# Perceiver layers: cross-attention, delta-rule recurrence, self-attention and two expert feed-forward blocks

A Trainium2 kernel in raw Bass, and a series of changes to it. Each change is traced through the code, then its result is given.

The kernel runs a stack of stages on activations `X` in SBUF, with one instruction stream per engine and hand-written semaphore waits between them. In the delta-rule stage Vector runs eight trips of eight steps, keeps a ring of eight `state` buffers and counts its own instructions in `tok`, while Pool multiplies each state by a query and folds the products into `O`, counted in `q_read` and `o_part`. In the first expert stage the Tensor engine writes gate and up products to PSUM banks 0 to 3 and `down` results to banks 4 and 5, and Vector adds them into `X` with `weigh`. The semaphores `h0_done`, `d_ready` and `y0_taken` order these two engines. Some semaphores start at one through an early `sem_inc`, and the thresholds on them include that offset.

## The inputs

The reference program's inputs, by name, type and shape:

~~~text
x: float32 [8, 64, 256]
ctx_1024: float32 [8, 1601, 256]
fside_1xSxS2_0: float32 [1, 64, 1601]
L0_xattn_W1: float32 [256, 256]
L0_xattn_b1: float32 [256]
L0_xattn_W2: float32 [256, 256]
L0_xattn_b2: float32 [256]
L0_attn_Wq: float32 [256, 256]
L0_attn_Wk: float32 [256, 256]
L0_attn_Wv: float32 [256, 256]
L0_attn_Wb: float32 [16, 256]
L0_attn_Wo: float32 [256, 256]
L0_attn_conv_q: float32 [256, 4]
L0_attn_conv_k: float32 [256, 4]
L0_attn_conv_v: float32 [256, 4]
L0_attn_o_norm_w: float32 [16]
L0_ffn_gate_w: float32 [16, 256]
L0_ffn_expert_bias: float32 [16]
L0_ffn_w_gate: float32 [16, 256, 256]
L0_ffn_w_up: float32 [16, 256, 256]
L0_ffn_w_down: float32 [16, 256, 256]
L0_ffn_shared_gate_w: float32 [256, 256]
L0_ffn_shared_up_w: float32 [256, 256]
L0_ffn_shared_down_w: float32 [256, 256]
L1_xattn_w_sim: float32 [768]
L1_xattn_b_sim: float32 [1]
L1_xattn_W_qv: float32 [1024, 256]
L1_xattn_b_qv: float32 [256]
L1_attn_Wq: float32 [256, 256]
L1_attn_bq: float32 [256]
L1_attn_Wk: float32 [256, 256]
L1_attn_bk: float32 [256]
L1_attn_Wv: float32 [256, 256]
L1_attn_bv: float32 [256]
L1_attn_Wo: float32 [256, 256]
L1_attn_bo: float32 [256]
L1_ffn_Wr: float32 [8, 256]
L1_ffn_br: float32 [8]
L1_ffn_W1: float32 [8, 1024, 256]
L1_ffn_b1: float32 [8, 1024]
L1_ffn_W2: float32 [8, 256, 1024]
L1_ffn_b2: float32 [8, 256]
~~~

## The kernel

This version passes the check below. Parts that the changes do not touch are left out, as marked.

~~~python
from contextlib import ExitStack
import concourse.bass as bass
from concourse import mybir
F32 = mybir.dt.float32
ALU = mybir.AluOpType
ACT = mybir.ActivationFunctionType
AX = mybir.AxisListType
P = 128
B, S, D = 8, 64, 256
T = B * S
NT = T // P
DC = D // P
KEYS = 1601
KT = -(-KEYS // P)
BANK = 512
KB4 = -(-KEYS // BANK)
H, HD = 16, 16
HC = H // DC
TAPS = 4
E0 = 16
E1, F1 = 8, 1024
FC = F1 // P
ROUTE = 2.826
SCALE = D ** -0.5
UNROLL = 8
GROUP = 4
STEPS = 6
CUT = -1.0e30
W1T, W2T, W2N, W1N, AK, AV, AQ, AO, SQ, SK, SV, SO = range(12)
C_B1, C_B2, C_CONV, C_ON, C_S1, C_S2, C_S3, C_BQ, C_BK, C_F1 = 0, 2, 4, 28, 30, 32, 34, 36, 38, 40
NCOLS = C_F1 + E1 * FC
R_QV, R_BV, R_BO, R_EB, R_BR, R_SIM = 0, 256, 512, 768, 784, 792
NROWS = 793
N_BETA, N_GATE, N_ROUTE, NNARROW = 0, 16, 32, 40
def keys_of(j, width):
    return min(KEYS, (j + 1) * width) - j * width
def perceiver(nc, x_in, ctx_n, ctx_t, mask_in, w_small, cols_in, rows_in, narrow_in, wqv_in,
              w_ffn0, w_ffn1, b2_in, out, stages):
    with ExitStack() as ctx:
        def sb(name, shape):
            return ctx.enter_context(nc.sbuf_tensor(name, shape, F32))
        def sem(name):
            return ctx.enter_context(nc.semaphore(name))
        X = sb("X", [P, NT, D])
        XN = sb("XN", [P, NT, D])
        XT = sb("XT", [P, DC, T])
        W = sb("W", [P, 12, DC, D])
# ... lines 48 to 60 left out
        CTX_T = sb("CTX_T", [P, 2, 2, DC, KEYS])
        CTX_N = sb("CTX_N", [P, 2, 2, KT, D])
        ps = ctx.enter_context(nc.psum_tensor("ps", [P, 8, BANK], F32))
        psf = ps[:].rearrange("p b n -> p (b n)")
        scratch = nc.dram_tensor("scratch", [4, B, D, S], F32, kind="Internal").ap()
        scratch_beta = nc.dram_tensor("scratch_beta", [B, H, S], F32, kind="Internal").ap()
        def cut(at, *shape):
            n = 1
            for m in shape:
                n *= m
            v = big[:, at:at + n]
            if len(shape) == 2:
                v = v.rearrange("p (a b) -> p a b", a=shape[0])
            elif len(shape) == 3:
                v = v.rearrange("p (a b c) -> p a b c", a=shape[0], b=shape[1])
            return v
# ... lines 77 to 79 left out
        QT = cut(8132, DC, T)
        HA, HB = cut(9156, DC, T), cut(10180, DC, T)
        F3, F4 = cut(9156, DC, T), cut(10180, DC, T)
        HQT = cut(11204, DC, T)
        OT = cut(11204, DC, P)
# ... lines 85 to 93 left out
        WQV = cut(4804, 2 * NT, D)
        battv = batt.rearrange("p (a b) -> p a b", a=2)
        Y = [[cut(1024 * z + 512 * m, B, S) for m in range(DC)] for z in range(3)]
        raw = [cut(3072 + 1024 * z, HD, S) for z in range(3)]
        KN = cut(6144, S + 1, HD)
        KB = cut(7184, S + 1, HD)
        VB = cut(8224, S + 1, HD)
        QN = cut(9264, S, HD)
# ... lines 102 to 111 left out
        O = cut(0, HD, S)
        OS = cut(1024, HD, S)
# ... lines 114 to 117 left out
        G = cut(6144, DC, T)
        HT = [cut(7168, DC, T), cut(8192, DC, T)]
# ... lines 120 to 123 left out
        KM = [cut(0, HC, T), cut(4096, HC, T)]
        QTT = cut(8192, DC, T)
        PA = [cut(9216, H, S), cut(10240, H, S)]
        PAT = [cut(11264, HC, P), cut(12288, HC, P)]
        ON = cut(13312, D)
        OAT = cut(13568, DC, P)
        am, asum = cut(13824, H), cut(13840, H)
        bkm = cut(13856, HC)
        XD = cut(11264, DC, B, 2 * S)
        VM = CTX_N[:].rearrange("p a b c k -> p (a b c k)")[:, 0:B * H * HD].rearrange(
            "p (b h m) -> p b h m", b=B, h=HC)
        HF = cut(0, FC, T)
# ... lines 136 to 179 left out
        def w_of(n, c, m):
            return W[:, n, c, m * P:(m + 1) * P]
        def bcast(v, shape):
            return v.rearrange("p (n o) -> p n o", o=1).to_broadcast(shape)
        def bcast_mid(v, shape):
            return v.rearrange("p (o n) -> p o n", o=1).to_broadcast(shape)
        @block.sync
        def _(sp):
            sp.dma_start(X[:], x_in).then_inc(ld_x, 16)
            sp.dma_start(W[:, 0:4], w_small[:, 0:4]).then_inc(ld_w, 16)
            sp.dma_start(cols[:], cols_in).then_inc(ld_w, 16)
            for r in range(2):
                sp.dma_start(CTX_T[:, r], ctx_t[r]).then_inc(ld_ct[r], 16)
# ... lines 193 to 196 left out
            def context(n):
                r = n % 2
                sp.wait_ge(sc_ready, KB4 * (n - 1))
                sp.dma_start(CTX_T[:, r], ctx_t[n % NT]).then_inc(ld_ct[r], 16)
                sp.wait_ge(pv_ready, n - 1)
                sp.dma_start(CTX_N[:, r], ctx_n[n % NT]).then_inc(ld_cn[r], 16)
# ... lines 203 to 210 left out
            if stages > 1:
# ... lines 212 to 230 left out
                for m in range(DC):
                    sp.dma_start(OTr[:, m].rearrange("p (b t) -> p b t", b=B),
                                 scratch[3, :, m * P:(m + 1) * P, :].rearrange("b c t -> c b t")).then_inc(o_in, 16)
            if stages > 2:
                sp.wait_ge(xa_done, 2)
                for r in range(4):
                    sp.dma_start(W0[r], w_ffn0[r]).then_inc(ld_w0[r], 16)
                with sp.Fori(1, E0 // 4) as g:
                    for r in range(4):
                        sp.wait_ge(d_ready, 8 * g + 2 * r - 6)
                        sp.dma_start(W0[r], w_ffn0[bass.ds(4 * g + r, 1)].rearrange(
                            "e p a b c -> p (e a) b c")).then_inc(ld_w0[r], 16)
                sp.wait_ge(d_ready, 2 * (E0 - 3))
                sp.dma_start(W0[0], w_ffn0[E0]).then_inc(ld_w0[0], 16)
            if stages > 3:
                sp.wait_ge(xa_done, 3)
# ... lines 247 to 264 left out
        def _(pool):
            n = [0]
            def chain(ins):
                n[0] += 1
                ins.then_inc(pol, 1)
                pool.wait_ge(pol, n[0])
            pool.memset(eps5[:], 1e-5).then_inc(consts, 1)
            pool.memset(eps6[:], 1e-6).then_inc(consts, 1)
            chain(pool.memset(ident[:], 0.0))
            pool.affine_select(out=ident[:], in_=ident[:], compare_op=ALU.not_equal, fill=1.0, base=0,
                               pattern=[[-1, P]], channel_multiplier=1).then_inc(consts, 1)
            chain(pool.memset(headmask[:], 1.0))
            chain(pool.affine_select(out=headmask[:], in_=headmask[:], compare_op=ALU.is_ge, fill=0.0, base=0,
                                     pattern=[[-HD, HC]], channel_multiplier=1))
            pool.affine_select(out=headmask[:], in_=headmask[:], compare_op=ALU.is_ge, fill=0.0, base=HD - 1,
                               pattern=[[HD, HC]], channel_multiplier=-1).then_inc(consts, 1)
            pool.iota(index[:], pattern=[[0, NT], [1, E1]], base=-E1, channel_multiplier=0,
                      allow_small_or_imprecise_dtypes=True).then_inc(consts, 1)
            if stages > 1:
                pool.wait_ge(q_done, 1)
                pool.sem_inc(q_read, 1)
                pool.sem_inc(o_part, 1)
                with pool.Fori(0, S // UNROLL) as g:
                    for half in range(UNROLL // GROUP):
                        part = g * 10 + (5 * half + 1)
                        pool.wait_ge(o_part, part)
                        for r in range(GROUP):
                            t = UNROLL * g + GROUP * half + r
                            pool.wait_ge(tok, STEPS * t + 7)
                            pool.tensor_tensor(qS[:, HD * r:HD * (r + 1)], state[GROUP * half + r],
                                               QN[:, bass.ds(t, 1)].to_broadcast([P, HD, HD]),
                                               ALU.mult).then_inc(q_read, 1)
                        pool.wait_ge(q_read, UNROLL * g + (GROUP * (half + 1) + 1))
                        pool.tensor_tensor(tr8, qS[:, :, 0:8], qS[:, :, 8:16], ALU.add).then_inc(o_part, 1)
                        pool.wait_ge(o_part, part + 1)
                        pool.tensor_tensor(tr4, tr8[:, :, 0:4], tr8[:, :, 4:8], ALU.add).then_inc(o_part, 1)
                        pool.wait_ge(o_part, part + 2)
                        pool.tensor_tensor(tr2, tr4[:, :, 0:2], tr4[:, :, 2:4], ALU.add).then_inc(o_part, 1)
                        pool.wait_ge(o_part, part + 3)
                        pair = tr2.rearrange("p (t m) d -> p t m d", t=GROUP)
                        pool.tensor_tensor(O[:, :, bass.ds(UNROLL * g + GROUP * half, GROUP)].rearrange("p m t -> p t m"),
                                           pair[:, :, :, 0], pair[:, :, :, 1], ALU.add).then_inc(o_part, 2)
            if stages > 4:
                pool.wait_ge(ln_xt, 10)
                for c in range(DC):
                    pool.tensor_copy(XD[:, c].rearrange("p b (o z) -> p b o z", o=2),
                                     XT[:, c].rearrange("p (b o z) -> p b o z", b=B, o=1).to_broadcast(
                                         [P, B, 2, S])).then_inc(xd_ready, 1)
        @block.scalar
        def _(act):
            n = [0]
            def chain(ins):
                n[0] += 1
                ins.then_inc(sca, 1)
                act.wait_ge(sca, n[0])
            act.wait_ge(consts, 2)
            def norm(k):
                act.wait_ge(ln_stat, k + 1)
                act.activation(std[:], mv[:, :, 1], ACT.Sqrt, bias=eps5[:]).then_inc(ln_std, 1)
                act.wait_ge(ln_tr, 2 * k + 1)
                act.activation(XT[:, 0], ps[:, 6], ACT.Copy).then_inc(ln_xt, 1)
            def cross(s):
                def exp(p):
                    n = NT * s + p
                    act.wait_ge(mx_ready, n + 1)
                    act.activation(prob[p % 2], prob[p % 2], ACT.Exp, bias=nmx[:, p:p + 1],
                                   accum_out=den[:, p:p + 1]).then_inc(ex_ready, 1)
                exp(0)
                for p in range(NT):
# ... lines 334 to 350 left out
                    if s == 0:
                        if p:
                            act.wait_ge(on_ready, p)
                        act.activation(OT, ps[:, 6, 0:D].rearrange("p (c q) -> p c q", c=DC),
                                       ACT.Copy).then_inc(ot_ready, 1)
                    else:
                        act.activation(HQT[:, :, P * p:P * (p + 1)],
                                       ps[:, 6, 0:D].rearrange("p (c q) -> p c q", c=DC),
# ... lines 359 to 362 left out
            act.wait_ge(ld_w, 32)
            for k, (dst, bias, scale) in enumerate(((HA, C_B1, 1.0), (HB, C_B2, 1.0), (HA, None, 1.0), (QT, None, SCALE))):
                act.wait_ge(pj_ready, 2 * k + 1)
                if bias is None:
                    act.activation(dst[:, 0], ps[:, 2 * (k % 2)], ACT.Copy, scale=scale).then_inc(pj_a, 1)
                else:
                    act.activation(dst[:, 0], ps[:, 2 * (k % 2)], ACT.Identity,
                                   bias=cols[:, bias:bias + 1]).then_inc(pj_a, 1)
            cross(0)
            if stages > 1:
# ... lines 373 to 375 left out
                for k in range(6):
# ... lines 377 to 379 left out
                    act.activation(Y[z][m], ps[:, k].rearrange("p (b t) -> p b t", b=B), ACT.Copy,
                                   scale=cols[:, c:c + 1]).then_inc(first_tap, 1)
                for k in range(6):
                    z, m = divmod(k, 2)
# ... lines 384 to 390 left out
            if stages > 2:
                norm(2)
                act.wait_ge(gt_ready, 1)
                act.activation(sg, ps[:, 4, 0:NT * E0].rearrange("p (a b) -> p a b", a=NT), ACT.Sigmoid).then_inc(gt_act, 1)
                def silu(count, m):
                    act.wait_ge(gu_ready, count)
                    act.activation(G[:, m], ps[:, 2 * m], ACT.Silu).then_inc(silu0, 1)
# ... lines 398 to 400 left out
            if stages > 3:
                norm(3)
                cross(1)
                act.wait_ge(small_v, 1)
                act.activation(batt[0:NT], batt[0:NT], ACT.Exp).then_inc(small_a, 1)
            if stages > 4:
                norm(4)
                for m in range(DC):
                    act.wait_ge(qk_ready, m + 1)
                    act.activation(QTT[:, m], ps[:, m], ACT.Identity,
                                   bias=cols[:, C_BQ + m:C_BQ + m + 1]).then_inc(q_taken, 1)
                act.wait_ge(small_v, 2)
                act.wait_ge(qk_ready, DC + 1)
                for h in range(HC):
# ... lines 415 to 424 left out
            if stages > 5:
                norm(5)
                act.wait_ge(route_done, 2)
                with act.Fori(0, E1) as e:
                    for f in range(0, FC, 2):
                        act.wait_ge(f_ready, FC * e + f + 1)
                        act.activation(HF[:, f], ps[:, f % 4], ACT.Relu,
                                       bias=cols[:, bass.ds(FC * e + (C_F1 + f), 1)]).then_inc(relu_a, 1)
        @block.vector
        def _(dve):
            n = [0]
            def chain(ins):
                n[0] += 1
                ins.then_inc(vec, 1)
                dve.wait_ge(vec, n[0])
            def norm(k):
                for i in range(NT):
                    dve.bn_stats(stats[:, i], X[:, i]).then_inc(vec, 1)
                    n[0] += 1
                dve.wait_ge(vec, n[0])
                for i in range(NT):
                    last = dve.bn_aggr(mv[:, i], stats[:, i])
                last.then_inc(ln_stat, 1)
                dve.wait_ge(ln_std, k + 1)
                chain(dve.reciprocal(std[:], std[:]))
                for i in range(NT):
                    dve.tensor_scalar(XN[:, i], X[:, i], mv[:, i, 0:1], std[:, i:i + 1], ALU.subtract,
                                      ALU.mult).then_inc(ln_xn, 1)
                dve.wait_ge(ln_tr, 2 * k + 2)
                dve.tensor_copy(XT[:, 1], ps[:, 7]).then_inc(ln_xt, 1)
            def cross(s):
                def scores(p):
                    k = NT * s + p
                    for j in range(KB4):
# ... lines 459 to 464 left out
                        else:
                            dve.tensor_scalar(prob[p % 2][:, at], ps[:, j, 0:w], crow[:, p:p + 1], None,
                                              ALU.add).then_inc(sc_taken, 1)
                    dve.wait_ge(sc_taken, KB4 * (k + 1))
                    chain(dve.reduce_max(mx[:, p:p + 1], prob[p % 2], axis=AX.X))
                    dve.tensor_scalar(nmx[:, p:p + 1], mx[:, p:p + 1], -1.0, None, ALU.mult).then_inc(mx_ready, 1)
                def share(p):
                    dve.wait_ge(ex_ready, NT * s + p + 1)
                    chain(dve.reciprocal(rec[:, p:p + 1], den[:, p:p + 1]))
                    dve.tensor_scalar(prob[p % 2], prob[p % 2], rec[:, p:p + 1], None, ALU.mult).then_inc(nrm_ready, 1)
                scores(0)
                if s:
                    share(0)
                for p in range(NT):
# ... lines 479 to 482 left out
                    if s == 0:
                        dve.wait_ge(on_ready, p + 1)
                        chain(dve.reciprocal(rec[:, p:p + 1], den[:, p:p + 1]))
                        chain(dve.scalar_tensor_tensor(X[:, p], ps[:, 7, 0:D], rec[:, p:p + 1], X[:, p],
                                                       ALU.mult, ALU.add))
                        dve.sem_inc(on_taken, 1)
            dve.wait_ge(ld_x, 16)
            norm(0)
            dve.wait_ge(ld_w, 32)
            for k, (dst, bias) in enumerate(((HA, C_B1), (HB, C_B2), (HA, None), (QT, None))):
                dve.wait_ge(pj_ready, 2 * k + 2)
                if bias is None:
                    dve.tensor_scalar(dst[:, 1], ps[:, 2 * (k % 2) + 1], SCALE if k == 3 else 1.0, None,
                                      ALU.mult).then_inc(pj_v, 1)
                else:
                    dve.tensor_scalar(dst[:, 1], ps[:, 2 * (k % 2) + 1], cols[:, bias + 1:bias + 2], None,
                                      ALU.add).then_inc(pj_v, 1)
            dve.wait_ge(cr_ready, 1)
            chain(dve.tensor_scalar(crow, ps[:, 7, 0:NT], SCALE, None, ALU.mult))
            dve.wait_ge(ld_mask, 32)
            cross(0)
            dve.sem_inc(xa_done, 1)
            if stages > 1:
                norm(1)
                dve.wait_ge(ld_rest, 48)
                for k in range(6):
# ... lines 509 to 512 left out
                    for back in range(1, TAPS):
                        ins = dve.scalar_tensor_tensor(Y[z][m][:, :, back:S], pre[:, :, 0:S - back],
                                                       cols[:, c + TAPS - 1 - back:c + TAPS - back],
                                                       Y[z][m][:, :, back:S], ALU.mult, ALU.add)
                        if back < TAPS - 1:
                            chain(ins)
                        else:
                            ins.then_inc(conv_done, 1)
                dve.wait_ge(y_in[0], 16)
# ... lines 522 to 530 left out
                dve.wait_ge(dl_a, 1)
                chain(dve.tensor_scalar(nk, nk, 1e-6, None, ALU.max))
                chain(dve.reciprocal(nk, nk))
                chain(dve.tensor_tensor(KN[:, 0:S].rearrange("p t d -> p d t"), raw[0],
                                        bcast_mid(nk, [P, HD, S]), ALU.mult))
                chain(dve.tensor_tensor(KB[:, 0:S], KN[:, 0:S], bcast(beta, [P, S, HD]), ALU.mult))
                dve.wait_ge(y_in[2], 16)
                chain(dve.tensor_tensor(sq, raw[2], raw[2], ALU.mult))
                dve.reduce_sum(ss, sq.rearrange("p d t -> p t d"), axis=AX.X).then_inc(dl_v, 1)
                dve.wait_ge(dl_a, 2)
                chain(dve.tensor_scalar(nk, nk, 1e-6, None, ALU.max))
                chain(dve.reciprocal(nk, nk))
                chain(dve.tensor_scalar(nk, nk, HD ** -0.5, None, ALU.mult))
                dve.tensor_tensor(QN.rearrange("p t d -> p d t"), raw[2],
                                  bcast_mid(nk, [P, HD, S]), ALU.mult).then_inc(q_done, 1)
                dve.wait_ge(q_done, 1)
                sqt = sq.rearrange("p d t -> p (d t)").rearrange("p (t d) -> p t d", d=HD)
                chain(dve.tensor_tensor(sqt[:, 0:S - 1], KB[:, 1:S], KN[:, 0:S - 1], ALU.mult))
                chain(dve.reduce_sum(nega[:, 1:S], sqt[:, 0:S - 1], axis=AX.X))
                chain(dve.tensor_scalar(nega[:, 1:S], nega[:, 1:S], -1.0, None, ALU.mult))
                dve.memset(state[UNROLL - 1], 0.0).then_inc(tok, 2)
                dve.wait_ge(tok, 2)
                dve.tensor_copy(uu[0], VB[:, 0]).then_inc(tok, 1)
                with dve.Fori(0, S // UNROLL) as g:
                    for r in range(UNROLL):
                        t = UNROLL * g + r
                        base = (STEPS * UNROLL) * g + STEPS * r + 3
                        old, new = state[(r - 1) % UNROLL], state[r]
                        u, unext = uu[r % 2], uu[(r + 1) % 2]
                        dve.wait_ge(tok, base - 2)
                        dve.tensor_tensor(kS, old, KB[:, bass.ds(t + 1, 1)].to_broadcast([P, HD, HD]),
                                          ALU.mult).then_inc(tok, 1)
                        dve.wait_ge(tok, base)
                        dve.tensor_tensor(outer, bcast(u, [P, HD, HD]),
                                          KN[:, bass.ds(t, 1)].to_broadcast([P, HD, HD]), ALU.mult).then_inc(tok, 1)
                        dve.wait_ge(tok, base + 1)
                        dve.reduce_sum(rsum, kS, axis=AX.X).then_inc(tok, 1)
                        if r == 0:
                            dve.wait_ge(q_read, UNROLL * g + 1)
                        dve.wait_ge(tok, base + 2)
                        dve.tensor_tensor(new, old, outer, ALU.add).then_inc(tok, 1)
                        dve.wait_ge(tok, base + 3)
                        dve.tensor_tensor(wv, VB[:, bass.ds(t + 1, 1)].rearrange("p o m -> p (o m)"), rsum,
                                          ALU.subtract).then_inc(tok, 1)
                        dve.wait_ge(tok, base + 5)
                        dve.scalar_tensor_tensor(unext, u, nega[:, bass.ds(t + 1, 1)], wv, ALU.mult,
                                                 ALU.add).then_inc(tok, 1)
                dve.wait_ge(o_part, 10 * (S // UNROLL) + 1)
                chain(dve.tensor_tensor(OS, O, O, ALU.mult))
                dve.reduce_sum(ss, OS.rearrange("p m t -> p t m"), axis=AX.X).then_inc(dl_v, 1)
                dve.wait_ge(dl_a, 3)
                chain(dve.reciprocal(nk, nk))
                dve.tensor_tensor(O, O, bcast_mid(nk, [P, HD, S]), ALU.mult).then_inc(o_ready, 1)
                for m in range(DC):
                    dve.wait_ge(o_in, 32)
                    chain(dve.tensor_scalar(OTr[:, m], OTr[:, m], cols[:, C_ON:C_ON + 1], None, ALU.mult))
                dve.sem_inc(o_ready, 1)
                for i in range(NT):
                    dve.wait_ge(ap_ready, 8 + i)
                    chain(dve.tensor_tensor(X[:, i], ps[:, i, 0:D], X[:, i], ALU.add))
                dve.sem_inc(xa_done, 1)
            if stages > 2:
                norm(2)
                dve.wait_ge(gt_act, 1)
                chain(dve.tensor_tensor(sel, sg, bcast_mid(rows[:, R_EB:R_EB + E0], [P, NT, E0]), ALU.add))
                for i in range(NT):
                    chain(dve.max(top8[:, i], sel[:, i]))
                    chain(dve.match_replace(rep[:, i], top8[:, i], sel[:, i], CUT))
                chain(dve.tensor_tensor(rep, sel, rep, ALU.not_equal))
                chain(dve.tensor_tensor(cw[:, :, 0:E0], sg, rep, ALU.mult))
                chain(dve.reduce_sum(csum, cw[:, :, 0:E0], axis=AX.X))
                chain(dve.reciprocal(csum, csum))
                chain(dve.tensor_scalar(csum, csum, ROUTE, None, ALU.mult))
                chain(dve.tensor_tensor(cw[:, :, 0:E0], cw[:, :, 0:E0], bcast(csum, [P, NT, E0]), ALU.mult))
                chain(dve.memset(cw[:, :, E0:E0 + 1], 1.0))
                def gated(count, m, buf):
                    dve.wait_ge(silu0, count)
                    dve.tensor_tensor(HT[buf][:, m], ps[:, 2 * m + 1], G[:, m], ALU.mult).then_inc(h0_done, 1)
                def weigh(e, two_e):
                    for i in range(NT):
                        if i % 2 == 0:
                            dve.wait_ge(d_ready, two_e + i // 2 + 1)
                        w = cw[:, i, bass.ds(e, 1)] if not isinstance(e, int) else cw[:, i, e:e + 1]
                        dve.scalar_tensor_tensor(X[:, i], ps[:, 4 + i // 2, D * (i % 2):D * (i % 2 + 1)], w, X[:, i],
                                                 ALU.mult, ALU.add).then_inc(y0_taken, 1)
                for m in range(DC):
                    gated(m + 1, m, 0)
                dve.sem_inc(y0_taken, 1)
                with dve.Fori(0, E0 // 4) as g:
                    for r in range(4):
                        e = 4 * g + r
                        for m in range(DC):
                            gated(8 * g + 2 * r + 2 + m + 1, m, (r + 1) % 2)
                        dve.wait_ge(y0_taken, 16 * g + (4 * r + 1))
                        weigh(e, 8 * g + 2 * r)
                dve.wait_ge(y0_taken, 4 * E0 + 1)
                weigh(E0, 2 * E0)
                dve.wait_ge(y0_taken, 4 * (E0 + 1) + 1)
                dve.sem_inc(xa_done, 1)
            if stages > 3:
                norm(3)
                dve.wait_ge(ln_xt, 8)
                for c in range(DC):
                    dve.tensor_scalar(QT[:, c], XT[:, c], cols[:, C_S3 + c:C_S3 + c + 1],
                                      cols[:, C_S2 + c:C_S2 + c + 1], ALU.mult, ALU.add).then_inc(pj_v, 1)
                dve.wait_ge(cr_ready, 2)
                chain(dve.tensor_scalar(crow, ps[:, 7, 0:NT], rows[:, R_SIM:R_SIM + 1], None, ALU.add))
                cross(1)
                for i in range(NT):
                    chain(dve.tensor_tensor(X[:, i], X[:, i], rows[:, R_QV:R_QV + D], ALU.add))
                dve.wait_ge(small_pe, 1)
                pm = ps[0:NT, 7, 0:P].rearrange("p (a b) -> p a b", a=2)
                chain(dve.reduce_max(bsum[0:NT], pm, axis=AX.X))
                dve.tensor_tensor(battv[0:NT], pm, bcast(bsum[0:NT], [NT, 2, S]), ALU.subtract).then_inc(small_v, 1)
                dve.wait_ge(small_a, 2)
                chain(dve.reduce_sum(bsum[0:NT], battv[0:NT], axis=AX.X))
                chain(dve.reciprocal(bsum[0:NT], bsum[0:NT]))
                chain(dve.tensor_tensor(battv[0:NT], battv[0:NT], bcast(bsum[0:NT], [NT, 2, S]), ALU.mult))
                chain(dve.memset(bmask, 0.0))
                dve.sem_inc(mx_ready, 1)
                dve.wait_ge(small_pe, 2)
                for half in range(2):
                    q = slice(S * half, S * (half + 1))
                    chain(dve.tensor_copy(bmask[q, :, half], ps[q, 7, 128:128 + NT]))
                dve.sem_inc(mx_ready, 1)
                dve.wait_ge(small_pe, 3)
                chain(dve.tensor_copy(hcb, ps[:, 7, 256:256 + DC * B].rearrange("p (a b) -> p a b", a=DC)))
                dve.wait_ge(ot_ready, 2 * NT)
                for c in range(DC):
                    chain(dve.tensor_tensor(F3[:, c], XT[:, c], HQT[:, c], ALU.mult))
                    chain(dve.tensor_tensor(F4[:, c].rearrange("p (b t) -> p b t", b=B),
                                            XT[:, c].rearrange("p (b t) -> p b t", b=B),
                                            bcast(hcb[:, c], [P, B, S]), ALU.mult))
                dve.sem_inc(mx_ready, 1)
                for i in range(NT):
                    dve.wait_ge(small_pe, 4 + i)
                    chain(dve.tensor_tensor(X[:, i], ps[:, i, 0:D], X[:, i], ALU.add))
                dve.sem_inc(xa_done, 1)
            if stages > 4:
                norm(4)
                chain(dve.tensor_scalar(bkm, headmask[:], cols[:, C_BK:C_BK + 1], None, ALU.mult))
                dve.sem_inc(small_v, 1)
                for i in range(NT):
                    chain(dve.tensor_tensor(X[:, i], X[:, i], rows[:, R_BO:R_BO + D], ALU.add))
                chain(dve.memset(VM, 0.0))
                dve.wait_ge(qk_ready, DC + 2)
                for h in range(HC):
                    dve.tensor_scalar(KM[1][:, h], ps[:, 3], cols[:, C_BK + 1:C_BK + 2],
                                      headmask[:, h:h + 1], ALU.add, ALU.mult).then_inc(k_v, 1)
                for b in range(B):
                    dve.wait_ge(v_ready, b + 1)
                    for half in range(2):
                        q = slice(S * half, S * (half + 1))
                        src = ps[q, 4 + b % 4, 0:D].rearrange("p (j h m) -> p j h m", h=2, m=HD)[:, :, half]
                        bias = rows[q, R_BV:R_BV + D].rearrange("p (j h m) -> p j h m", h=2, m=HD)[:, :, half]
                        dve.tensor_tensor(VM[q, b, :, HD * half:HD * (half + 1)], src, bias, ALU.add).then_inc(v_taken, 1)
                def scaled(i):
                    dve.wait_ge(as_ready, i + 1)
                    sc = psf[:, 0:H * S].rearrange("p (h z) -> p h z", h=H)
                    chain(dve.reduce_max(am, sc, axis=AX.X))
                    dve.tensor_tensor(PA[i % 2], sc, bcast(am, [P, H, S]), ALU.subtract).then_inc(sub_done, 1)
                def weighted(i):
                    dve.wait_ge(at_ready, 2 * i + 2)
                    dve.tensor_copy(PAT[i % 2][:, 4:8], ps[:, 3].rearrange("p (a b) -> p a b", b=P)).then_inc(at_v, 1)
                    chain(dve.reduce_sum(asum, PA[i % 2], axis=AX.X))
                    chain(dve.reciprocal(asum, asum))
                    dve.wait_ge(ao_ready, i + 1)
                    dve.tensor_tensor(ON.rearrange("p (h m) -> p h m", h=H),
                                      ps[:, 4, 0:D].rearrange("p (h m) -> p h m", h=H),
                                      bcast(asum, [P, H, HD]), ALU.mult).then_inc(aon_ready, 1)
                    dve.wait_ge(ay_ready, i + 1)
                    dve.tensor_tensor(X[:, i], ps[:, 5, D:2 * D], X[:, i], ALU.add).then_inc(ay_taken, 1)
# ... lines 703 to 707 left out
                dve.wait_ge(ay_taken, NT)
                dve.sem_inc(xa_done, 1)
            if stages > 5:
                norm(5)
# ... lines 712 to 740 left out
        def _(pe):
            pe.wait_ge(consts, 5)
            def norm(k):
                for c in range(DC):
                    for i in range(NT):
                        if c == 0:
                            pe.wait_ge(ln_xn, NT * k + i + 1)
                        last = pe.transpose(ps[:, 6 + c, P * i:P * (i + 1)], XN[:, i, P * c:P * (c + 1)], ident[:])
                    last.then_inc(ln_tr, 1)
                pe.wait_ge(ln_xt, 2 * k + 2)
            def linear(dst, w, src, m):
                for c in range(DC):
                    last = pe.matmul(dst, w_of(w, c, m), src[:, c], start=(c == 0), stop=(c == DC - 1))
                return last
            def cross(s):
# ... lines 756 to 770 left out
                for p in range(NT):
# ... lines 772 to 790 left out
                    for c in range(DC):
                        for half in range(2):
                            q = P * c + S * half
                            for j in range(KT):
                                w = keys_of(j, P)
                                last = pe.matmul(ps[:, 6, q:q + S], CTX_N[0:w, k % 2, half, j, P * c:P * (c + 1)],
                                                 probT[p % 2][0:w, j, S * half:S * (half + 1)],
                                                 start=(j == 0), stop=(j == KT - 1))
                    last.then_inc(pv_ready, 1)
# ... lines 800 to 814 left out
            for i in range(NT):
                q = slice(P * i, P * (i + 1))
                terms = [(HA, C_B1, c) for c in range(DC)] + [(HB, C_B2, c) for c in range(DC)]
                for k, (src, col, c) in enumerate(terms):
                    last = pe.matmul(ps[:, 7, i:i + 1], src[:, c, q], cols[:, col + c:col + c + 1],
                                     start=(k == 0), stop=(k == 3))
            last.then_inc(cr_ready, 1)
# ... lines 822 to 824 left out
            if stages > 1:
# ... lines 826 to 835 left out
                for i in range(NT):
                    for c in range(DC):
                        last = pe.matmul(ps[:, i, 0:D], OTr[:, c, P * i:P * (i + 1)], W[:, AO, c],
                                         start=(c == 0), stop=(c == DC - 1))
                    last.then_inc(ap_ready, 1)
            def gates(col, width, at):
                for i in range(NT):
                    for c in range(DC):
                        last = pe.matmul(ps[:, 4, width * i:width * (i + 1)], XT[:, c, P * i:P * (i + 1)],
                                         narrow[:, c, col:col + width], start=(c == 0), stop=(c == DC - 1))
                last.then_inc(gt_ready, 1)
            if stages > 2:
                norm(2)
                gates(N_GATE, E0, 4)
                pe.wait_ge(gt_act, 1)
                def gate_up(buf, loaded, free):
                    pe.wait_ge(ld_w0[buf], loaded)
                    for m in range(DC):
                        if free is not None:
                            pe.wait_ge(h0_done, free + m)
                        for part in range(2):
                            for c in range(DC):
                                last = pe.matmul(ps[:, 2 * m + part], W0[buf][:, part, c, P * m:P * (m + 1)],
                                                 XT[:, c], start=(c == 0), stop=(c == DC - 1))
                        last.then_inc(gu_ready, 1)
                def down(buf, done, taken):
                    pe.wait_ge(h0_done, done)
                    pe.wait_ge(y0_taken, taken)
                    for i in range(NT):
                        for c in range(DC):
                            last = pe.matmul(ps[:, 4 + i // 2, D * (i % 2):D * (i % 2 + 1)],
                                             HT[buf % 2][:, c, P * i:P * (i + 1)], W0[buf][:, 2, c],
                                             start=(c == 0), stop=(c == DC - 1))
                        if i % 2:
                            last.then_inc(d_ready, 1)
                gate_up(0, 16, None)
                with pe.Fori(0, E0 // 4) as g:
                    for r in range(4):
                        gate_up((r + 1) % 4, 16 * g + (16 if r < 3 else 32), 8 * g + 2 * r + 1)
                        down(r, 8 * g + 2 * r + 2, 16 * g + (4 * r + 1))
                down(0, 2 * (E0 + 1), 4 * E0 + 1)
            if stages > 3:
                norm(3)
                for i in range(NT):
                    for c in range(DC):
                        last = pe.matmul(ps[:, 7, i:i + 1], XT[:, c, P * i:P * (i + 1)],
                                         cols[:, C_S1 + c:C_S1 + c + 1], start=(c == 0), stop=(c == DC - 1))
                last.then_inc(cr_ready, 1)
                pe.wait_ge(pj_v, 6)
                cross(1)
                pe.wait_ge(mx_ready, 2 * NT)
                pe.wait_ge(nrm_ready, NT)
                pe.transpose(ps[0:NT, 7, 0:P], mx, ident[:]).then_inc(small_pe, 1)
                pe.wait_ge(mx_ready, 2 * NT + 1)
                pe.transpose(ps[:, 7, 128:128 + NT], batt[0:NT], ident[0:NT, 0:NT]).then_inc(small_pe, 1)
                pe.wait_ge(mx_ready, 2 * NT + 2)
                for c in range(DC):
                    for i in range(NT):
                        at = 256 + B * c + 2 * i
# ... lines 895 to 905 left out
            if stages > 4:
# ... lines 907 to 922 left out
                def scores(i):
                    if i:
                        pe.wait_ge(sub_done, i)
                    for m in range(DC):
                        for half in range(2):
                            q = P * i + S * half
                            last = pe.matmul(ps[S * half:S * (half + 1), m], QTT[:, m, q:q + S],
                                             KM[m][:, :, q:q + S], start=True, stop=True)
                    last.then_inc(as_ready, 1)
                scores(0)
                for i in range(NT):
# ... lines 934 to 946 left out
                    pe.wait_ge(at_v, i + 1)
                    for half in range(2):
                        for j in range(HC):
                            last = pe.matmul(ps[S * half:S * (half + 1), 4, 32 * j:32 * (j + 1)],
                                             PAT[i % 2][:, j, S * half:S * (half + 1)], VM[:, 2 * i + half, j],
                                             start=True, stop=True)
                    last.then_inc(ao_ready, 1)
# ... lines 954 to 1004 left out
STAGES = 6
def kernel(x, ctx_1024, fside_1xSxS2_0, L0_xattn_W1, L0_xattn_b1, L0_xattn_W2, L0_xattn_b2, L0_attn_Wq, L0_attn_Wk,
# ... lines 1007 to 1015 left out
    def chunked(w):
        w = a(w)
        *lead, r, n = w.shape
        return np.moveaxis(w.reshape(*lead, r // P, P, n), -3, -2)
    def turned(w):
        return np.swapaxes(a(w), -1, -2)
    def columns(v):
        return a(v).reshape(-1, P).T
    def taps(w):
        return chunked(w).reshape(P, DC * TAPS)
    def spread(v):
        return np.broadcast_to(a(v).reshape(1, -1), (P, a(v).size))
    arrays = {
# ... lines 1029 to 1036 left out
        "cols": np.concatenate([
            columns(L0_xattn_b1), columns(L0_xattn_b2), taps(L0_attn_conv_k), taps(L0_attn_conv_v), taps(L0_attn_conv_q),
            np.tile(a(L0_attn_o_norm_w), HC).reshape(P, 1), np.zeros((P, 1), np.float32), columns(L1_xattn_w_sim),
# ... lines 1040 to 1054 left out
    args = [nc.dram_tensor(f"in_{k}", v.shape, F32, kind="ExternalInput").ap() for k, v in arrays.items()]
    args.append(nc.dram_tensor("out", (P, NT, D), F32, kind="ExternalOutput").ap())
# ... lines 1057 to 1060 left out
~~~

## The check

Each version is built for the chip and then run in the instruction-level simulator with its race detector on. The run must end, and the outputs must be finite and agree with the reference within bounds. A version can fail by a data race (a PSUM bank conflict among them), a semaphore race, a deadlock, NaN or inf, wrong values, a read of memory that it has not written, or a refusal by the build. The simulator fills memory that was never written with NaN and refuses most reads of bytes that still belong to an earlier tile.

## Change 1, to the kernel above

~~~diff
--- before.py
+++ after.py
@@ -554,7 +554,7 @@
                 with dve.Fori(0, S // UNROLL) as g:
                     for r in range(UNROLL):
                         t = UNROLL * g + r
-                        base = (STEPS * UNROLL) * g + STEPS * r + 3
+                        base = (STEPS * UNROLL) * g + STEPS * r + 2
                         old, new = state[(r - 1) % UNROLL], state[r]
                         u, unext = uu[r % 2], uu[(r + 1) % 2]
                         dve.wait_ge(tok, base - 2)
@@ -566,7 +566,7 @@
                         dve.wait_ge(tok, base + 1)
                         dve.reduce_sum(rsum, kS, axis=AX.X).then_inc(tok, 1)
                         if r == 0:
-                            dve.wait_ge(q_read, UNROLL * g + 1)
+                            dve.wait_ge(q_read, UNROLL * g)
                         dve.wait_ge(tok, base + 2)
                         dve.tensor_tensor(new, old, outer, ALU.add).then_inc(tok, 1)
                         dve.wait_ge(tok, base + 3)
~~~

The change lowers `base`, from which the Vector loop derives its `tok` waits, by one, and lowers the loop's `q_read` wait by one. Two things are to be checked: whether each `tok` wait still covers the instruction whose result the next one reads, and whether the `q_read` wait covers every Pool read of the `state` buffers that the new block overwrites.

The `memset` adds two to `tok` and the copy into `uu[0]` adds one, so step t starts at 6t + 3. `kS`, `outer`, `rsum`, `new`, `wv` and `unext` then raise it to 6t + 4 up to 6t + 9. `base` is now 6t + 2. At step 0 `dve.wait_ge(tok, base)` asks for 2, which the `memset` alone supplies. `outer` then reads `u`, which is `uu[0]`, and the copy that writes it is the third increment. No wait covers that read, so it is a data race.

The same shortfall leaves `unext` reading `wv`, written directly before it: `base + 5` is 6t + 7, the count of `new`. Vector program order is no data fence on a chip.

`q_read` stands at 8g + 1 after g blocks. A wait for 8g leaves out Pool's product on `state[7]` at step 8g - 1, and r = 7 of block g overwrites that buffer. This second fault needs g = 1, so the read of `uu[0]` in step 0 is met first.

Verdict: it fails with a data race.

Result: the version failed with a data race.

~~~text
RaceCondition: Single-core race (core 0)
READ(big) without proper synchronization with prior op WRITE(big) which is DVE instruction #104, but this READ is only synchronized with DVE instructions through #103.
Prior Instruction I-898 : DVE TensorCopy wait:S[tok]>=2 out=[dt.float32@big_set+3616:[[14336, 128], [1, 16]]] in=[dt.float32@big_set+8224:[[14336, 128], [1, 16]]]  update:S[tok]++1
Current Instruction I-923 : DVE TensorTensor out=[dt.float32@big_set+3328:[[14336, 128], [1, 256]]] in=[dt.float32@big_set+3616:[[14336, 128], [1, 16], [0, 16]], dt.float32@big_set:R[DVE_tmp_930][[14336, 128], [0, 16], [1, 16]]] op=AluOpType.mult  update:S[tok]++1
~~~

## Change 2, to the kernel above

~~~diff
--- before.py
+++ after.py
@@ -548,8 +548,8 @@
                 chain(dve.tensor_tensor(sqt[:, 0:S - 1], KB[:, 1:S], KN[:, 0:S - 1], ALU.mult))
                 chain(dve.reduce_sum(nega[:, 1:S], sqt[:, 0:S - 1], axis=AX.X))
                 chain(dve.tensor_scalar(nega[:, 1:S], nega[:, 1:S], -1.0, None, ALU.mult))
-                dve.memset(state[UNROLL - 1], 0.0).then_inc(tok, 2)
-                dve.wait_ge(tok, 2)
+                dve.memset(state[UNROLL - 1], 0.0).then_inc(tok, 1)
+                dve.wait_ge(tok, 1)
                 dve.tensor_copy(uu[0], VB[:, 0]).then_inc(tok, 1)
                 with dve.Fori(0, S // UNROLL) as g:
                     for r in range(UNROLL):
~~~

The change makes the `memset` of `state[UNROLL - 1]` add one to `tok` instead of two and lowers the wait behind it to match. Two things are to be checked: whether each `tok` wait in the Vector loop can be met by increments issued before it, and whether Pool's wait for `STEPS * t + 7` is reached only after `state` for step `t` is written.

The `memset` now brings `tok` to 1 and the copy into `uu[0]` to 2, while `base` at step 0 stays 3. The waits before `kS`, `outer`, `rsum`, `new` and `wv` ask for 1, 3, 4, 5 and 6. `kS` raises `tok` to 3, `outer` to 4, `rsum` to 5, `new` to 6 and `wv` to 7, so all of them are met. The `q_read` wait asks for 1, which Pool's `sem_inc` supplies. Then `dve.wait_ge(tok, base + 5)` asks for 8 with seven increments issued, and the eighth belongs to `unext`, which stands behind this very wait.

Pool's wait for step 0 asks for 7, one past the 6 of the write of `state[0]`, so that read is covered and the first product runs. Its next wait asks for 13, and increments 8 to 13 all lie behind Vector's held wait.

Vector waits for its own later instruction and Pool waits for Vector. The `o_ready` increments after the loop are never issued, and any engine that waits for them stays parked: a deadlock.

Verdict: it deadlocks.

Result: the version deadlocked.

~~~text
DeadlockException: Deadlock detected!
simulate(): machine quiescent with 45 timeline(s) still parked — deadlock:
  core 0 I-103: parked on SemWait { wait: SyncWait { sync_type: semaphore, id: 162, ant_name: Some("o_ready"), wait_mode: sem_ge_imm, wait_value: Some(1), wait_reg: None }, receive_overhead_ns: 0 }
  core 0 I-2475: parked on DeviceAcquire { device: Engine { engine: PE, component: WAIT_STAGE }, role: OTHER, parts: DeviceParts { mask: 65535, mode: 0 } }
  core 0 I-2475: parked on SemWait { wait: SyncWait { sync_type: semaphore, id: 162, ant_name: Some("o_ready"), wait_mode: sem_ge_imm, wait_value: Some(2), wait_reg: None }, receive_overhead_ns: 29 }
  core 0 I-2476: parked on DeviceAcquire { device: Engine { engine: PE, component: WAIT_STAGE }, role: OTHER, parts: DeviceParts { mask: 65535, mode: 0 } }
[cut]
~~~

## Change 3, to the kernel above

~~~diff
--- before.py
+++ after.py
@@ -282,11 +282,9 @@
                       allow_small_or_imprecise_dtypes=True).then_inc(consts, 1)
             if stages > 1:
                 pool.wait_ge(q_done, 1)
-                pool.sem_inc(q_read, 1)
-                pool.sem_inc(o_part, 1)
                 with pool.Fori(0, S // UNROLL) as g:
                     for half in range(UNROLL // GROUP):
-                        part = g * 10 + (5 * half + 1)
+                        part = g * 10 + 5 * half
                         pool.wait_ge(o_part, part)
                         for r in range(GROUP):
                             t = UNROLL * g + GROUP * half + r
@@ -294,7 +292,7 @@
                             pool.tensor_tensor(qS[:, HD * r:HD * (r + 1)], state[GROUP * half + r],
                                                QN[:, bass.ds(t, 1)].to_broadcast([P, HD, HD]),
                                                ALU.mult).then_inc(q_read, 1)
-                        pool.wait_ge(q_read, UNROLL * g + (GROUP * (half + 1) + 1))
+                        pool.wait_ge(q_read, UNROLL * g + GROUP * (half + 1))
                         pool.tensor_tensor(tr8, qS[:, :, 0:8], qS[:, :, 8:16], ALU.add).then_inc(o_part, 1)
                         pool.wait_ge(o_part, part + 1)
                         pool.tensor_tensor(tr4, tr8[:, :, 0:4], tr8[:, :, 4:8], ALU.add).then_inc(o_part, 1)
@@ -548,13 +546,13 @@
                 chain(dve.tensor_tensor(sqt[:, 0:S - 1], KB[:, 1:S], KN[:, 0:S - 1], ALU.mult))
                 chain(dve.reduce_sum(nega[:, 1:S], sqt[:, 0:S - 1], axis=AX.X))
                 chain(dve.tensor_scalar(nega[:, 1:S], nega[:, 1:S], -1.0, None, ALU.mult))
-                dve.memset(state[UNROLL - 1], 0.0).then_inc(tok, 2)
-                dve.wait_ge(tok, 2)
+                dve.memset(state[UNROLL - 1], 0.0).then_inc(tok, 1)
+                dve.wait_ge(tok, 1)
                 dve.tensor_copy(uu[0], VB[:, 0]).then_inc(tok, 1)
                 with dve.Fori(0, S // UNROLL) as g:
                     for r in range(UNROLL):
                         t = UNROLL * g + r
-                        base = (STEPS * UNROLL) * g + STEPS * r + 3
+                        base = (STEPS * UNROLL) * g + STEPS * r + 2
                         old, new = state[(r - 1) % UNROLL], state[r]
                         u, unext = uu[r % 2], uu[(r + 1) % 2]
                         dve.wait_ge(tok, base - 2)
@@ -566,7 +564,7 @@
                         dve.wait_ge(tok, base + 1)
                         dve.reduce_sum(rsum, kS, axis=AX.X).then_inc(tok, 1)
                         if r == 0:
-                            dve.wait_ge(q_read, UNROLL * g + 1)
+                            dve.wait_ge(q_read, UNROLL * g)
                         dve.wait_ge(tok, base + 2)
                         dve.tensor_tensor(new, old, outer, ALU.add).then_inc(tok, 1)
                         dve.wait_ge(tok, base + 3)
@@ -575,7 +573,7 @@
                         dve.wait_ge(tok, base + 5)
                         dve.scalar_tensor_tensor(unext, u, nega[:, bass.ds(t + 1, 1)], wv, ALU.mult,
                                                  ALU.add).then_inc(tok, 1)
-                dve.wait_ge(o_part, 10 * (S // UNROLL) + 1)
+                dve.wait_ge(o_part, 10 * (S // UNROLL))
                 chain(dve.tensor_tensor(OS, O, O, ALU.mult))
                 dve.reduce_sum(ss, OS.rearrange("p m t -> p t m"), axis=AX.X).then_inc(dl_v, 1)
                 dve.wait_ge(dl_a, 3)
@@ -615,17 +613,16 @@
                                                  ALU.mult, ALU.add).then_inc(y0_taken, 1)
                 for m in range(DC):
                     gated(m + 1, m, 0)
-                dve.sem_inc(y0_taken, 1)
                 with dve.Fori(0, E0 // 4) as g:
                     for r in range(4):
                         e = 4 * g + r
                         for m in range(DC):
                             gated(8 * g + 2 * r + 2 + m + 1, m, (r + 1) % 2)
-                        dve.wait_ge(y0_taken, 16 * g + (4 * r + 1))
+                        dve.wait_ge(y0_taken, 16 * g + 4 * r)
                         weigh(e, 8 * g + 2 * r)
-                dve.wait_ge(y0_taken, 4 * E0 + 1)
+                dve.wait_ge(y0_taken, 4 * E0)
                 weigh(E0, 2 * E0)
-                dve.wait_ge(y0_taken, 4 * (E0 + 1) + 1)
+                dve.wait_ge(y0_taken, 4 * (E0 + 1))
                 dve.sem_inc(xa_done, 1)
             if stages > 3:
                 norm(3)
@@ -872,8 +869,8 @@
                 with pe.Fori(0, E0 // 4) as g:
                     for r in range(4):
                         gate_up((r + 1) % 4, 16 * g + (16 if r < 3 else 32), 8 * g + 2 * r + 1)
-                        down(r, 8 * g + 2 * r + 2, 16 * g + (4 * r + 1))
-                down(0, 2 * (E0 + 1), 4 * E0 + 1)
+                        down(r, 8 * g + 2 * r + 2, 16 * g + 4 * r)
+                down(0, 2 * (E0 + 1), 4 * E0)
             if stages > 3:
                 norm(3)
                 for i in range(NT):
~~~

The change removes the starting increments of `q_read`, `o_part` and `y0_taken`, reduces that of `tok`, and lowers most thresholds on these semaphores by one. Two things are to be checked: whether Pool's unchanged `tok` wait for `STEPS * t + 7` is always reached and covers the write of `state`, and whether the `y0_taken` waits in `down` and before `weigh` count all earlier `weigh` updates.

The `memset` gives `tok` 1, which the wait for 1 covers, and the copy into `uu[0]` gives 2. Step t therefore starts at 6t + 2, the new `base`, and `kS`, `outer`, `rsum`, `new`, `wv`, `unext` raise it to 6t + 3 up to 6t + 8. Pool's 6t + 7 is `wv`, one past the add that writes `state`. Vector's only loop wait on Pool asks for 8g products. The last of these needs `tok` 48g + 1, and Vector has by then issued at least 48g + 2, so the count is always reached. Pool's `q_read` wait equals the products issued so far. Each half adds five to `o_part`, and eight trips give the 80 that Vector awaits.

`weigh` adds NT = 4 to `y0_taken`, so 4e updates precede expert e. With e = 4g + r, `down` and Vector both ask for 16g + 4r = 4e. The last expert asks for 64 = 4 × 16, and the wait before `xa_done` for 68 = 4 × 17. Every threshold names all earlier updates.

Verdict: it passes the check.

Result: the version passed the check.

## Change 4, to the kernel above

~~~diff
--- before.py
+++ after.py
@@ -294,7 +294,7 @@
                             pool.tensor_tensor(qS[:, HD * r:HD * (r + 1)], state[GROUP * half + r],
                                                QN[:, bass.ds(t, 1)].to_broadcast([P, HD, HD]),
                                                ALU.mult).then_inc(q_read, 1)
-                        pool.wait_ge(q_read, UNROLL * g + (GROUP * (half + 1) + 1))
+                        pool.wait_ge(q_read, UNROLL * g + GROUP * (half + 1))
                         pool.tensor_tensor(tr8, qS[:, :, 0:8], qS[:, :, 8:16], ALU.add).then_inc(o_part, 1)
                         pool.wait_ge(o_part, part + 1)
                         pool.tensor_tensor(tr4, tr8[:, :, 0:4], tr8[:, :, 4:8], ALU.add).then_inc(o_part, 1)
~~~

The change lowers by one the `q_read` count that Pool awaits before it adds the halves of `qS` into `tr8`. Two things are to be checked: whether that count, given the initial `pool.sem_inc(q_read, 1)`, covers all `GROUP` products written to `qS`, and whether Pool's program order alone may stand in for a wait between a product and the `tr8` add.

`pool.sem_inc(q_read, 1)` runs once, and each of the `GROUP` = 4 products adds one. In the first half of trip 0 the products raise `q_read` to 2, 3, 4 and 5. The wait now asks for 8 × 0 + 4 × 1 = 4, which the third product supplies. The product with r = 3 writes rows 48 to 63 of `qS` and is not counted, while the `tr8` add reads all 64 rows.

Product and add share Pool's queue, product first. The Trainium skill's GPSIMD engine page says that completion, when the data has landed in SBUF and not merely been pushed, gates only what waits on the instruction's semaphore and does not hold back the next Pool instruction. The stale read measured there is across cores, whereas here each core stays on its own 16 partitions, so it is not that case. The check's race detector still takes no order from the queue. The `tr8` read of the fourth product's rows is a data race in the first trip.

Verdict: it fails with a data race.

Result: the version failed with a data race.

~~~text
RaceCondition: Single-core race (core 0)
READ(big) without proper synchronization with prior op WRITE(big) which is Pool instruction #17, but this READ is only synchronized with Pool instructions through #16.
Prior Instruction I-297 :  PL TensorTensor out=[dt.float32@big_set+4864:[[14336, 128], [1, 256]]] in=[dt.float32@big_set+12338:[[14336, 128], [1, 256]], dt.float32@big_set:R[Pool_tmp_304][[14336, 128], [0, 16], [1, 16]]] op=AluOpType.mult  update:S[q_read]++1
Current Instruction I-309 :  PL TensorTensor wait:S[q_read]>=R[Pool_tmp_306] out=[dt.float32@big_set+5120:[[14336, 128], [1, 512]]] in=[dt.float32@big_set+4096:[[14336, 128], [16, 64], [1, 8]], dt.float32@big_set+4104:[[14336, 128], [16, 64], [1, 8]]] op=AluOpType.add  update:S[o_part]++1
~~~

## Change 5, on top of change 3

~~~diff
--- before.py
+++ after.py
@@ -288,7 +288,7 @@
                         pool.wait_ge(o_part, part)
                         for r in range(GROUP):
                             t = UNROLL * g + GROUP * half + r
-                            pool.wait_ge(tok, STEPS * t + 7)
+                            pool.wait_ge(tok, STEPS * t + 6)
                             pool.tensor_tensor(qS[:, HD * r:HD * (r + 1)], state[GROUP * half + r],
                                                QN[:, bass.ds(t, 1)].to_broadcast([P, HD, HD]),
                                                ALU.mult).then_inc(q_read, 1)
@@ -547,7 +547,6 @@
                 chain(dve.reduce_sum(nega[:, 1:S], sqt[:, 0:S - 1], axis=AX.X))
                 chain(dve.tensor_scalar(nega[:, 1:S], nega[:, 1:S], -1.0, None, ALU.mult))
                 dve.memset(state[UNROLL - 1], 0.0).then_inc(tok, 1)
-                dve.wait_ge(tok, 1)
                 dve.tensor_copy(uu[0], VB[:, 0]).then_inc(tok, 1)
                 with dve.Fori(0, S // UNROLL) as g:
                     for r in range(UNROLL):
~~~

The change lowers Pool's per-step `tok` wait from `STEPS * t + 7` to `STEPS * t + 6` and removes the Vector wait between the `memset` of `state[UNROLL - 1]` and the copy into `uu[0]`. Two things are to be checked: whether `STEPS * t + 6` covers the write of `state` for step `t`, and whether a wait covers the `memset` before the first `kS` product reads it.

In the version it starts from, the `memset` and the copy into `uu[0]` bring `tok` to 2, so step t raises it from 6t + 3 at `kS` to 6t + 6 at `new` and 6t + 8 at `unext`. Pool's wait for 6t + 6 names the increment of the add that writes `state` for step t. This place holds.

At step 0 `old` is `state[(r - 1) % UNROLL]` with r = 0, that is `state[7]`, the buffer the `memset` fills. With `dve.wait_ge(tok, 1)` gone, the one `tok` wait between the fill and `kS` is `dve.wait_ge(tok, base - 2)`. `base` is 2 there, so it asks for 0 and passes at once. The wait for 2 comes only after `kS`.

The product reads `state[7]` with no wait covering its fill: a data race. The Trainium skill's VectorE page reports that one intervening Vector op removed the stale reads it measured, and the copy into `uu[0]` stands in between. By that measurement the breach is of the race detector's rule, and no harm on the chip is shown.

Verdict: it fails with a data race.

Result: the version failed with a data race.

~~~text
RaceCondition: Single-core race (core 0)
READ(big) without proper synchronization with prior op WRITE(big) which is DVE instruction #103, but this READ is only synchronized with DVE instructions through #102.
Prior Instruction I-892 : DVE Memset wait:S[vec]>=51 out=[dt.float32@big_set+13362:[[14336, 128], [1, 256]]] mode=Const constant=0  update:S[tok]++1
Current Instruction I-902 : DVE TensorTensor out=[dt.float32@big_set+3072:[[14336, 128], [1, 256]]] in=[dt.float32@big_set+13362:[[14336, 128], [1, 256]], dt.float32@big_set:R[DVE_tmp_913][[14336, 128], [0, 16], [1, 16]]] op=AluOpType.mult  update:S[tok]++1
~~~

## Change 6, on top of change 3

~~~diff
--- before.py
+++ after.py
@@ -288,7 +288,7 @@
                         pool.wait_ge(o_part, part)
                         for r in range(GROUP):
                             t = UNROLL * g + GROUP * half + r
-                            pool.wait_ge(tok, STEPS * t + 7)
+                            pool.wait_ge(tok, STEPS * t + 6)
                             pool.tensor_tensor(qS[:, HD * r:HD * (r + 1)], state[GROUP * half + r],
                                                QN[:, bass.ds(t, 1)].to_broadcast([P, HD, HD]),
                                                ALU.mult).then_inc(q_read, 1)
~~~

The change lowers the `tok` count that Pool awaits before each product into `qS` from `STEPS * t + 7` to `STEPS * t + 6`. Two things are to be checked: whether that count is reached only once the add into `new` of step `t` is complete, and whether the `q_read` wait at `r == 0` still keeps Vector from overwriting a `state` buffer that Pool has yet to read.

In the version it starts from, `tok` is 2 when step 0 begins, and each step adds six. `kS` brings the count to 6t + 3, `outer` to 6t + 4, `rsum` to 6t + 5 and `dve.tensor_tensor(new, old, outer, ALU.add)` to 6t + 6. Pool's threshold is exactly the increment attached to that add. `new` is `state[r]` with r = t mod 8, and Pool reads `state[GROUP * half + r]`, the same buffer for the same t. The read follows the completed write.

Each product adds one to `q_read`, which starts at 0, so blocks 0 to g - 1 contribute 8g. Vector's `dve.wait_ge(q_read, UNROLL * g)` at r = 0 asks for all of them before it overwrites `state[0]`, and the writes to `state[1]` through `state[7]` in that block stand behind the same wait. Product t reads its buffer in block g, and the next write of that buffer is step t + 8 in block g + 1, behind a wait for 8(g + 1). Vector overwrites no buffer that Pool has yet to read.

Verdict: it passes the check.

Result: the version passed the check.

## Change 7, on top of change 6

~~~diff
--- before.py
+++ after.py
@@ -613,6 +613,7 @@
                                                  ALU.mult, ALU.add).then_inc(y0_taken, 1)
                 for m in range(DC):
                     gated(m + 1, m, 0)
+                dve.sem_inc(y0_taken, 1)
                 with dve.Fori(0, E0 // 4) as g:
                     for r in range(4):
                         e = 4 * g + r
~~~

The change adds a `dve.sem_inc(y0_taken, 1)` before the expert loop and leaves every `y0_taken` threshold as it stands. Two things are to be checked: whether the wait in `down` covers all `weigh` reads of `ps` banks 4 and 5 before they are overwritten, and whether the Vector waits on `y0_taken` cover the last update of each `X[:, i]` before it is next read.

`weigh` adds one to `y0_taken` for each of its four `i`, and at i = 3 it reads `ps[:, 5, 256:512]`. The version it starts from has no initial increment, and `down` for expert e asks for 16g + 4r = 4e. With the added `sem_inc`, 1 + 3 = 4 already satisfies `down` for expert 1 while the i = 3 read of `weigh(0)` is uncounted. Its `h0_done` wait asks for 4, which Vector supplies with the `gated` products before `weigh(0)`. At i = 2 `down` writes `ps[:, 5, 0:256]`. The Trainium skill's PSUM page makes a Tensor write and a Vector read in one bank and quadrant at the same time a collision even on disjoint columns, so this is a real fault.

Vector's own waits fall short by one too. Before `weigh(1)` the count 4 leaves out the update of `X[:, 3]`, which i = 3 reads again, and 68 before `xa_done` leaves out the last one. That second fault comes later: i = 2 and 3 of `weigh(1)` wait for `d_ready` 4, after the bank 5 matmuls of `down`. The bank conflict is met first.

Verdict: it fails with a data race.

Result: the version failed with a data race.

~~~text
PsumBankConflict: PSUM bank conflict (core 0): PE WRITE(ps) and the earlier DVE READ(ps) both use PSUM bank 5, partitions 0-31, and nothing orders them: the earlier instruction is DVE instruction #536 and engine PE is only synchronized with DVE instructions through #535. Two engines may not access one 2048-byte PSUM bank within the same 32-partition quadrant at the same time, reads included and whether or not their bytes overlap (here partitions 0-127 on DVE and 0-127 on PE): the bank is one single-ported RAM per partition and the hardware does not arbitrate. On trn2 the NEFF runs to completion and NRT reports TRAINIUM_NC_ERROR_TYPE_PSUM_COLLISION (NRT_EXEC_COMPLETED_WITH_ERR, code 1004), a colliding read can return corrupted data and a colliding Activation or DVE write is mostly dropped; measured for every pairing of a PE write, an Activation read or write and a DVE read or write in one block, clean across quadrants and across banks. Order the two with a semaphore wait, or put them on different banks. (neuron-cc's scheduler fences such pairs, in a pass concourse does not run; Tile serializes the accesses to each PSUM bank.)
[cut]
~~~

## Change 8, to the kernel above

~~~diff
--- before.py
+++ after.py
@@ -548,13 +548,13 @@
                 chain(dve.tensor_tensor(sqt[:, 0:S - 1], KB[:, 1:S], KN[:, 0:S - 1], ALU.mult))
                 chain(dve.reduce_sum(nega[:, 1:S], sqt[:, 0:S - 1], axis=AX.X))
                 chain(dve.tensor_scalar(nega[:, 1:S], nega[:, 1:S], -1.0, None, ALU.mult))
-                dve.memset(state[UNROLL - 1], 0.0).then_inc(tok, 2)
-                dve.wait_ge(tok, 2)
+                dve.memset(state[UNROLL - 1], 0.0).then_inc(tok, 1)
+                dve.wait_ge(tok, 1)
                 dve.tensor_copy(uu[0], VB[:, 0]).then_inc(tok, 1)
                 with dve.Fori(0, S // UNROLL) as g:
                     for r in range(UNROLL):
                         t = UNROLL * g + r
-                        base = (STEPS * UNROLL) * g + STEPS * r + 3
+                        base = (STEPS * UNROLL) * g + STEPS * r + 2
                         old, new = state[(r - 1) % UNROLL], state[r]
                         u, unext = uu[r % 2], uu[(r + 1) % 2]
                         dve.wait_ge(tok, base - 2)
~~~

The change makes the `memset` of `state[UNROLL - 1]` add one to `tok` instead of two, and lowers the wait behind it and the loop's `base` by one. Two things are to be checked: whether every `tok` wait in the Vector loop covers the result that its instruction reads, and whether Pool's unchanged wait for `STEPS * t + 7` can be met without Vector and Pool waiting on each other.

The `memset` brings `tok` to 1, the wait for 1 covers it, and the copy into `uu[0]` brings 2. `base` is 6t + 2, the count at which step t begins. `kS` reads `old` behind a wait for 6t, the count of the add of step t - 1, or of nothing at t = 0, where the wait for 1 has covered the `memset`. `outer` waits for 6t + 2, the copy or the previous `unext`. `rsum` waits for 6t + 3 (`kS`), `new` for 6t + 4 (`outer`), `wv` for 6t + 5 (`rsum`) and `unext` for 6t + 7 (`wv`). Each wait names the result read.

Pool's 6t + 7 is `wv` of step t, one past the write of `state` at 6t + 6. Vector's loop waits on Pool only at r = 0, for `q_read` 8g + 1: the initial one and 8g products. The last of these needs `tok` 48g + 1, and Vector has issued at least 48g + 2 before that wait. Pool's `o_part` and `q_read` waits count its own increments, so no circle closes.

Verdict: it passes the check.

Result: the version passed the check.
